# A change to a kernel

A Trainium2 kernel in raw Bass. Each change is traced through the code before it is run; then its result is given, and at the end why.

## The inputs

From the reference program:

~~~python
kernel_name = 'mk_xattn_seq_d1_seqx_r4_086c36'
~~~

The reference program's inputs, by name, type and shape:

~~~text
x: float32 [8, 256, 256]
ctx_1024: float32 [8, 77, 256]
L0_xattn_wq: float32 [256, 256]
L0_xattn_bq: float32 [256]
L0_xattn_wk: float32 [256, 256]
L0_xattn_bk: float32 [256]
L0_xattn_wv: float32 [256, 256]
L0_xattn_bv: float32 [256]
L0_xattn_wo: float32 [256, 256]
L0_xattn_bo: float32 [256]
L0_xattn_ln1_g: float32 [256]
L0_xattn_ln1_b: float32 [256]
L0_xattn_ln2_g: float32 [256]
L0_xattn_ln2_b: float32 [256]
L0_xattn_w1: float32 [256, 1024]
L0_xattn_b1: float32 [1024]
L0_xattn_w2: float32 [1024, 256]
L0_xattn_b2: float32 [256]
~~~

## The kernel

This version passes the check below. Parts that the changes do not touch are left out, as marked.

~~~python
import concourse.bass as bass
from concourse import mybir
from contextlib import ExitStack
def xattn_block_kernel(nc, x, ctx_in, wq, wk, wv, wo, w1, w2, columns, rows, out):
    f32, f16, i32 = mybir.dt.float32, mybir.dt.float16, mybir.dt.int32
    ALU, ACT, AX = mybir.AluOpType, mybir.ActivationFunctionType, mybir.AxisListType
    NBATCH, SQ, E = x.shape
    SK = ctx_in.shape[1]
    F = w1.shape[1]
    H = 16
    HD = E // H
    P = 128
    KT = E // P
    MT = F // P
    PAIRS = NBATCH // 2
    TOK = 2 * SQ
    TT = TOK // P
    NTOK = NBATCH * SQ
    CTOK = NBATCH * SK
    CSTART = [0, 128, 256, 384, CTOK - P]
    CTT = len(CSTART)
    CCH = CTOK // 2
    SK2 = 2 * SK
    NG = H // 2
    FILLS = [(0, 1, 2), (3, 4, 5), (6, 7)]
    NF = len(FILLS) * TT
    EPS = 1e-5
# ... lines 28 to 33 stand in the diff
        pos = slot // 2
        return 2 * ((pos % 2) * 4 + pos // 2) + slot % 2
    x_t = x.rearrange("b s e -> (b s) e").rearrange("(t p) e -> p t e", p=P)
    out_t = out.rearrange("b s e -> (b s) e").rearrange("(t p) e -> p t e", p=P)
    ctx_rows = ctx_in.rearrange("b s e -> (b s) e")
    stack = ExitStack()
    with stack:
        def sb(name, shape, dt):
            return stack.enter_context(nc.sbuf_tensor(name, shape, dt))
        def sem(name):
            return stack.enter_context(nc.semaphore(name))
        x_sb = sb("x_sb", [P, NTOK // P, E], f32)
        shared = sb("shared", [P, H * TOK], f32)
        shared_g = sb("shared_g", [P, MT * TOK], f32)
# ... lines 48 to 52 left out
        c_sb = in_shared(f32, CTT * E, "p (t e) -> p t e", e=E)
        wraw = {n: in_shared(f32, KT * E, "p (c n) -> p c n", n=E) for n in ("q", "k", "v")}
        wraw["o"] = sb("raw_o", [P, KT, E], f32)
        wraw["1"] = shared_g[:, 0:KT * F].rearrange("p (c n) -> p c n", n=F)
        wraw["2"] = shared_g[:, KT * F:KT * F + MT * E].rearrange("p (c n) -> p c n", n=E)
        wp = {n: sb(f"parts_{n}", [P, 2] + list(wraw[n].shape[1:]), f16) for n in wraw}
        cols = sb("cols", [P, 6 * KT + MT], f32)
        lng = {1: cols[:, 0:KT], 2: cols[:, 2 * KT:3 * KT]}
        lnb = {1: cols[:, KT:2 * KT], 2: cols[:, 3 * KT:4 * KT]}
        bcol = {"q": cols[:, 4 * KT:5 * KT], "k": cols[:, 5 * KT:6 * KT], "1": cols[:, 6 * KT:6 * KT + MT]}
        brows = sb("brows", [P, 3, E], f32)
        brow = {n: brows[:, j, :] for j, n in enumerate(("v", "o", "2"))}
        lnb1_rep = in_shared(f32, KT * P, "p (c n) -> p c n", n=P)
        bfull = {n: sb(f"bfull_{n}", [P, MT if n == "1" else KT], f32) for n in bcol}
        bscaled = {n: sb(f"bscaled_{n}", [P, KT], f32) for n in ("q", "k")}
        bv_full = sb("bv_full", [P, E], f32)
        bv_scaled = sb("bv_scaled", [P, E], f32)
# ... lines 70 to 74 left out
        scale_up = sb("scale_up", [P, 6], f32)
# ... lines 76 to 80 left out
        COL = {"q": 0, "k": 1, "v": 2, "1": 3, "o": 4, "2": 5}
# ... lines 82 to 87 left out
        c_hat = in_shared(f32, CTT * E, "p (t e) -> p t e", e=E)
        c_parts = in_shared(f16, CTT * E, "p (a t e) -> p a t e", a=2, e=E)
# ... lines 90 to 94 left out
        v_all = sb("v_all", [SK, NBATCH, E], f32)
        k_cur = sb("k_cur", [P, H, SK2], f16)
        v_cur = sb("v_cur", [SK, 2, H, 32], f32)
        x_hat = sb("x_hat", [P, TT, E], f32)
        x_parts = sb("x_parts", [P, 2, TT, E], f16)
# ... lines 100 to 109 left out
        o_nat = sb("o_nat", [P, TT, E], f32)
        o_parts = sb("o_parts", [P, 2, TT, E], f16)
        onT = sb("onT", [P, 2, KT, TOK], f16)
        x_res = sb("x_res", [P, TT, E], f32)
        x1 = sb("x1", [P, TT, E], f32)
        x1_res = sb("x1_res", [P, TT, E], f32)
        y_hat = sb("y_hat", [P, TT, E], f32)
        y_parts = sb("y_parts", [P, 2, TT, E], f16)
        yT = sb("yT", [P, 2, KT, TOK], f16)
        g_full = sb("g_full", [P, 2, TOK], f32)
        g_parts = shared_g[:, :].bitcast(f16).rearrange("p (a m n) -> p a m n", a=2, m=MT)
        g_hi, g_lo = g_parts[:, 0], g_parts[:, 1]
# ... lines 122 to 128 stand in the diff
        def half16(b):
            return bank[:, b, :].bitcast(f16)
        def transposed(half, first=4):
            return half16(first + half).rearrange("p (a k n) -> p a k n", a=2, k=KT)
        ld_c = [sem(f"ld_c{i}") for i in range(2)]
        ld_x = [sem(f"ld_x{i}") for i in range(PAIRS)]
        ld_w = {n: sem(f"ld_w{n}") for n in wraw}
        ld_cols, ld_rows = sem("ld_cols"), sem("ld_rows")
        pool_const = sem("pool_const")
        consts_ready = sem("consts_ready")
        lnb_rep_ready = sem("lnb_rep_ready")
        ln_step = {n: sem(f"ln_step_{n}") for n in ("c", "1", "rest", "2")}
        hat_ready = {n: sem(f"hat_ready_{n}") for n in ("c", "1", "2")}
        hi_ready = {n: sem(f"hi_ready_{n}") for n in ("c", "1", "2", "o")}
        rest_ready = sem("rest_ready")
# ... lines 144 to 146 left out
        bias_mm = {"a": sem("bias_mm_a"), "b": sem("bias_mm_b")}
        gained = {"a": sem("gained_a_ready"), "b": sem("gained_b_ready")}
# ... lines 149 to 151 left out
        scales_ready = {"a": sem("scales_ready_a"), "b": sem("scales_ready_b")}
        whi_ready = {n: sem(f"whi_{n}") for n in wraw}
        wlo_ready = {n: sem(f"wlo_{n}") for n in wraw}
        k_mm, khi_ready, klo_ready = sem("k_mm"), sem("khi_ready"), sem("klo_ready")
# ... lines 156 to 179 left out
        def _(sp):
            for i, (lo, hi) in enumerate(((0, 4), (4, 5))):
# ... lines 182 to 184 left out
            for n, w in (("k", wk), ("v", wv), ("q", wq)):
                sp.dma_start(wraw[n][:, :, :], w.rearrange("(c p) n -> p c n", p=P)).then_inc(ld_w[n], 16)
            sp.dma_start(x_sb[:, 0:TT, :], x_t[:, 0:TT, :]).then_inc(ld_x[0], 16)
            sp.dma_start(wraw["1"][:, :, :], w1.rearrange("(c p) n -> p c n", p=P)).then_inc(ld_w["1"], 16)
            for hh in range(2):
                for c1 in range(2):
                    src = wo.rearrange("(c k h r) n -> c h r k n", c=2, k=2, h=2)[c1, hh]
                    at = hh * 64 + c1 * 32
                    sp.dma_start(wraw["o"][at:at + 32, :, :], src).then_inc(ld_w["o"], 16)
            sp.dma_start(wraw["2"][:, :, :], w2.rearrange("(c p) n -> p c n", p=P)).then_inc(ld_w["2"], 16)
            for i in range(1, PAIRS):
                sp.dma_start(x_sb[:, i * TT:(i + 1) * TT, :], x_t[:, i * TT:(i + 1) * TT, :]).then_inc(ld_x[i], 16)
# ... lines 197 to 210 left out
            def store(f, t0, t1):
                for t in range(t0, t1):
                    sp.wait_ge(out_ready, f * TT + t + 1)
                    sp.dma_start(out_t[:, bass.ds(f * TT + t, 1), :], x1_res[:, t:t + 1, :]).then_inc(out_stored, 16)
            pack_q(0)
            pack_q(1)
            with sp.Fori(0, PAIRS - 2) as i:
# ... lines 218 to 220 left out
            store(PAIRS - 2, 0, TT)
            store(PAIRS - 1, 0, TT)
            sp.wait_ge(out_stored, 16 * TT * PAIRS)
        @block.gpsimd
        def _(pool):
            made = [0]
            def const_step(ins):
                made[0] += 1
                ins.then_inc(pool_const, 1)
# ... lines 230 to 240 left out
            for first in (0, 16):
                const_step(pool.affine_select(out=selector[96:128, :], in_=selector[96:128, :],
                                              compare_op=ALU.not_equal, fill=SEL, base=-first,
# ... lines 244 to 247 left out
            def share_magnitudes(g):
                pool.wait_ge(amax_ready[g], 6 if g == "a" else 4)
                pool.partition_all_reduce(amax_all[g][:, :], amax[g][:, :], P,
                                          bass.bass_isa.ReduceOp.max).then_inc(amax_shared[g], 1)
                pool.wait_ge(amax_shared[g], 1)
            def copy_v(a):
                wait(pool, pv_done, a * 4)
                pool.tensor_copy(v_cur[:, :, :, 0:HD],
                                 v_all[:, bass.ds(2 * a, 2), :].rearrange("p b (h d) -> p b h d", h=H))\
# ... lines 257 to 260 left out
                pool.tensor_tensor(x_res[:, :, :], x_sb[:, bass.ds(a * TT, TT), :],
                                   brow["o"][:, None, :].broadcast_to([P, TT, E]), ALU.add).then_inc(xres_ready, 1)
                pool.wait_ge(xres_ready, a + 1)
            def x1_with_bias(a):
                pool.wait_ge(x1_ready, a * TT + TT)
                wait(pool, out_stored, a * TT * 16)
                pool.tensor_tensor(x1_res[:, :, :], x1[:, :, :],
                                   brow["2"][:, None, :].broadcast_to([P, TT, E]), ALU.add).then_inc(x1res_ready, 1)
                pool.wait_ge(x1res_ready, a + 1)
            def normalise_x(a):
# ... lines 271 to 281 stand in the diff
                pool.tensor_tensor(x_parts[:, 0], x_hat[:, :, :], zero[:, :, None].broadcast_to([P, TT, E]), ALU.add)\
                    .then_inc(hi_ready["1"], 1)
                pool.wait_ge(hi_ready["1"], a + 1)
                pool.tensor_tensor(x_parts[:, 1], x_hat[:, :, :], x_parts[:, 0], ALU.subtract)\
                    .then_inc(lo_ready["1"], 1)
                pool.wait_ge(lo_ready["1"], a + 1)
            share_magnitudes("a")
            share_magnitudes("b")
            for b in range(NBATCH // 2):
                pool.wait_ge(v_copied, b + 1)
                pool.tensor_tensor(v_all[:, 2 * b:2 * b + 2, :], v_all[:, 2 * b:2 * b + 2, :],
                                   bv_scaled[0:SK, None, :].broadcast_to([SK, 2, E]), ALU.add).then_inc(v_ready, 1)
                pool.wait_ge(v_ready, b + 1)
            pool.wait_ge(ld_rows, 16)
            for i in range(PAIRS):
                pool.wait_ge(ld_x[i], 16)
# ... lines 298 to 302 left out
            with pool.Fori(0, PAIRS - 3) as i:
# ... lines 304 to 306 left out
            x1_with_bias(PAIRS - 2)
            x1_with_bias(PAIRS - 1)
        @block.scalar
        def _(act):
            def hi_part(n, a, src, dst):
                act.wait_ge(hat_ready[n], a + 1)
                act.activation(dst[:, 0], src[:, :, :], ACT.Copy).then_inc(hi_ready[n], 1)
            act.dma_start(cols[:, :], columns).then_inc(ld_cols, 16)
            act.dma_start(brows[:, :, :], rows.partition_broadcast(P)).then_inc(ld_rows, 16)
            act.wait_ge(pool_const, CONSTS)
            act.activation(k_cur[96:128, :, :], selector[96:128, :, None].broadcast_to([32, H, SK2]),
                           ACT.Copy).then_inc(consts_ready, 1)
            hi_part("c", 0, c_hat, c_parts)
            def context_hi(t):
                act.wait_ge(cT_done, t + 1)
                act.activation(cT[:, 0, :, t * P:CSTART[t] + P],
# ... lines 323 to 340 stand in the diff
                    act.activation(k_hi[:, h, c * CCH:(c + 1) * CCH], bank[:, K_BANKS[2 * h + c], 0:CCH], ACT.Identity,
# ... lines 342 to 356 stand in the diff
                    b0 = 2 * (s % 2)
                    act.activation(probs[:, 2 * s:2 * s + 2, :], bank[0:SK, b0:b0 + 2, :], ACT.Exp,
                                   scale=sc_exp[0:SK, :]).then_inc(exp_done, 1)
            def copy_o(a, g):
                act.wait_ge(pv_done, 4 * a + g + 1)
                act.activation(oT[:, g, :], bank[:, 4 + g % 2, :], ACT.Copy).then_inc(oT_ready, 1)
            def back(a):
                for t in range(TT):
                    act.wait_ge(onat_ready, TT * a + t + 1)
                    act.activation(o_parts[:, 0, t, :], o_nat[:, t, :], ACT.Copy).then_inc(hi_ready["o"], 1)
                act.wait_ge(onT_done, 2 * a + 1)
                act.activation(onT[:, :, :, 0:SQ], transposed(0), ACT.Copy).then_inc(onT_first, 1)
            def split_y(a):
                for t in range(TT):
                    act.wait_ge(hat_ready["2"], TT * a + t + 1)
                    act.activation(y_parts[:, 0, t, :], y_hat[:, t, :], ACT.Copy).then_inc(hi_ready["2"], 1)
            def copy_yT(f):
                act.wait_ge(yT_done, 2 * f + 1)
                act.activation(yT[:, :, :, 0:SQ], transposed(0), ACT.Copy).then_inc(yT_first, 1)
            def gelus(f, m0, m1):
                for m in range(m0, m1):
                    act.wait_ge(f1_done, f * MT + m + 1)
                    if m >= 2:
                        act.wait_ge(glo_ready, f * MT + m - 1)
                    act.activation(g_full[:, m % 2, :], bank[:, 6 + m % 2, :], ACT.Gelu,
                                   bias=bfull["1"][:, m:m + 1], scale=scale_dn[:, 3:4]).then_inc(gelu_done, 1)
                    act.wait_ge(gelu_done, f * MT + m + 1)
                    act.activation(g_hi[:, m, :], g_full[:, m % 2, :], ACT.Copy, scale=scale_up[:, 3:4])\
                        .then_inc(ghi_ready, 1)
            def pair(a, mlp=True, nxt=True):
                if mlp:
                    gelus(a - 1, 0, MT)
                first = 2 if mlp else 5
                exps(a, 0, first)
                if nxt:
                    queries_hi(a + 1, 0)
                exps(a, first, first + 1)
                if nxt:
                    queries_hi(a + 1, 1)
                exps(a, first + 1, 6)
                copy_o(a, 0)
                exps(a, 6, 8)
                for g in range(1, 4):
                    copy_o(a, g)
                back(a)
                split_y(a)
# ... lines 403 to 416 stand in the diff
                pair(i + 1)
            pair(PAIRS - 1, nxt=False)
            gelus(PAIRS - 1, 0, MT)
        @block.vector
        def _(dve):
            def row_stats(n, t, src):
                dve.bn_stats(ln_buf[n]["st"][:, t, :], src).then_inc(ln_step[n], 1)
            def inv_std(n, a, tiles, between=None):
                b = ln_buf[n]
                steps = tiles + 10 + 3 * NEWTON
                at = a * steps
                k = tiles
                between = dict(between or {})
                def results(more):
                    nonlocal k
                    if k - tiles in between:
                        between.pop(k - tiles)()
                    dve.wait_ge(ln_step[n], at + k)
                    k += more
                def vec(x):
                    return b[x][:, :]
                results(3)
                mean_e, mean_o = b["st"][:, :, 1], b["st"][:, :, 4]
                dve.tensor_tensor(vec("b"), mean_e, mean_o, ALU.subtract).then_inc(ln_step[n], 1)
                dve.tensor_tensor(vec("c"), b["st"][:, :, 2], b["st"][:, :, 5], ALU.add).then_inc(ln_step[n], 1)
                dve.tensor_tensor(vec("a"), mean_e, mean_o, ALU.add).then_inc(ln_step[n], 1)
                results(3)
                dve.tensor_tensor(vec("h"), vec("b"), vec("b"), ALU.mult).then_inc(ln_step[n], 1)
                dve.tensor_scalar(vec("y"), vec("c"), 1.0 / E, EPS, ALU.mult, ALU.add).then_inc(ln_step[n], 1)
                dve.tensor_scalar(vec("mean"), vec("a"), 0.5, None, ALU.mult).then_inc(ln_step[n], 1)
                results(1)
                dve.scalar_tensor_tensor(vec("v"), vec("h"), 0.25, vec("y"), ALU.mult, ALU.add)\
                    .then_inc(ln_step[n], 1)
                results(2)
                dve.tensor_scalar(vec("h").bitcast(i32), vec("v").bitcast(i32), 1, None,
                                  ALU.logical_shift_right).then_inc(ln_step[n], 1)
                dve.tensor_scalar(vec("c"), vec("v"), -0.5, None, ALU.mult).then_inc(ln_step[n], 1)
                results(1)
                dve.tensor_scalar(vec("y").bitcast(i32), vec("h").bitcast(i32), -1.0, RSQRT_SEED,
                                  ALU.mult, ALU.add).then_inc(ln_step[n], 1)
                for _ in range(NEWTON):
                    results(1)
                    dve.tensor_tensor(vec("a"), vec("y"), vec("y"), ALU.mult).then_inc(ln_step[n], 1)
                    results(1)
                    dve.tensor_tensor(vec("b"), vec("a"), vec("c"), ALU.mult).then_inc(ln_step[n], 1)
                    results(1)
                    dve.scalar_tensor_tensor(vec("y"), vec("b"), 1.5, vec("y"), ALU.add, ALU.mult)\
                        .then_inc(ln_step[n], 1)
                results(0)
                assert k == steps and not between, (k, steps, between)
            def normalised(n, t, src, hat):
                b = ln_buf[n]
                return dve.tensor_scalar(hat[:, t, :], src, b["mean"][:, t:t + 1], b["y"][:, t:t + 1],
                                         ALU.subtract, ALU.mult)
            def all_normalised(n, src, tiles, hat):
                for t in range(tiles):
                    ins = normalised(n, t, src(t), hat)
                ins.then_inc(hat_ready[n], 1)
            def lo_part(n, a, src, dst):
                dve.wait_ge(hi_ready[n], a + 1)
                dve.tensor_tensor(dst[:, 1], src[:, :, :], dst[:, 0], ALU.subtract).then_inc(lo_ready[n], 1)
            def gain(n, products):
                dve.wait_ge(bias_mm["a"], products)
                for c in range(KT):
                    dve.tensor_scalar(wraw[n][:, c, :], wraw[n][:, c, :], lng[1][:, c:c + 1], None, ALU.mult)\
                        .then_inc(gained["a"], 1)
            def magnitude(col, group, src, axis):
                dve.tensor_reduce(amax[group][:, col:col + 1], src, axis, ALU.max, apply_absolute_value=True)\
                    .then_inc(amax_ready[group], 1)
            def scales(group, lo, hi, pairs):
# ... lines 487 to 501 left out
                dve.tensor_scalar(scale_dn[:, lo:hi], inv[:, lo:hi], 1.0 / 16, None, ALU.mult).then_inc(s, 1)
                dve.wait_ge(s, k + 3)
                dve.reciprocal(scale_up[:, lo:hi], scale_dn[:, lo:hi]).then_inc(s, 1)
                dve.wait_ge(s, k + 4)
            def weight_lo(n, src):
                dve.wait_ge(whi_ready[n], 1)
                dve.scalar_tensor_tensor(wp[n][:, 1].rearrange("p c n -> p (c n)"),
                                         src.rearrange("p c n -> p (c n)"), scale_up[:, COL[n]:COL[n] + 1],
                                         wp[n][:, 0].rearrange("p c n -> p (c n)"),
                                         ALU.mult, ALU.subtract).then_inc(wlo_ready[n], 1)
            dve.wait_ge(ld_cols, 16)
            dve.tensor_copy(lnb1_rep[:, :, :], lnb[1][:, :, None].broadcast_to([P, KT, P])).then_inc(lnb_rep_ready, 1)
            dve.wait_ge(ld_c[0], 16)
            dve.wait_ge(ld_c[1], 16)
            for t in range(CTT):
                row_stats("c", t, c_sb[:, t, :])
            inv_std("c", 0, CTT, {14: lambda: gain("k", 1)})
            all_normalised("c", lambda t: c_sb[:, t, :], CTT, c_hat)
            gain("v", 2)
            gain("q", 3)
            dve.wait_ge(gained["a"], 3 * KT)
            for n in ("k", "v", "q"):
                magnitude(COL[n], "a", wraw[n][:, :, :], AX.XY)
            dve.tensor_tensor(bfull["q"][:, :], bank[:, 6, 0:KT], bcol["q"][:, :], ALU.add).then_inc(consts_ready, 1)
            dve.tensor_tensor(bfull["k"][:, :], bank[:, 6, KT:2 * KT], bcol["k"][:, :], ALU.add)\
                .then_inc(consts_ready, 1)
            dve.wait_ge(ld_rows, 16)
            dve.tensor_tensor(bv_full[:, :], bank[:, 5, 0:E], brow["v"][:, :], ALU.add).then_inc(consts_ready, 1)
            dve.wait_ge(consts_ready, 4)
            magnitude(3, "a", bfull["q"][:, :], AX.X)
            magnitude(4, "a", bfull["k"][:, :], AX.X)
            magnitude(5, "a", bv_full[:, :], AX.X)
            dve.wait_ge(pool_const, CONSTS)
            for u in range(2):
                dve.tensor_reduce(evenodd[:, u:u + 1], blocks[:, u:8:2], AX.X, ALU.add).then_inc(consts_ready, 1)
            def scales_a():
                scales("a", 0, 3, None)
                for n in ("q", "k"):
                    dve.tensor_scalar(bscaled[n][:, :], bfull[n][:, :], scale_up[:, COL[n]:COL[n] + 1], None, ALU.mult)
                dve.tensor_scalar(bv_scaled[:, :], bv_full[:, :], scale_up[:, 2:3], None, ALU.mult)
                dve.tensor_tensor(sc_exp0[:, :], scale_dn[:, 0:1], scale_dn[:, 1:2], ALU.mult)\
                    .then_inc(scales_ready["a"], 1)
                dve.wait_ge(scales_ready["a"], 1)
                dve.tensor_scalar(sc_exp[:, :], sc_exp0[:, :], float(HD) ** -0.5, None, ALU.mult)\
                    .then_inc(scales_ready["a"], 1)
            def context_lo(t):
                dve.wait_ge(cT_hi, t + 1)
                dve.tensor_copy(cT[:, 1, :, t * P:CSTART[t] + P],
                                half16(t % 4)[:, 2 * P:4 * P].rearrange("p (k n) -> p k n", k=KT)
                                [:, :, t * P - CSTART[t]:]).then_inc(cT_lo, 1)
            lo_part("c", 0, c_hat, c_parts)
            scales_a()
# ... lines 554 to 571 stand in the diff
                dve.wait_ge(khi_ready, kk + 1)
                dve.scalar_tensor_tensor(k_lo[:, h, c * CCH:(c + 1) * CCH], bank[:, K_BANKS[kk], 0:CCH],
                                         bscaled["k"][:, h:h + 1], k_hi[:, h, c * CCH:(c + 1) * CCH],
                                         ALU.add, ALU.subtract).then_inc(klo_ready, 1)
# ... lines 576 to 585 stand in the diff
                    dve.tensor_copy(xT[:, :, :, half * SQ:(half + 1) * SQ], transposed(half, first))\
                        .then_inc(xT_ready, 1)
            def queries_lo(a, h, first=4):
                dve.wait_ge(qhi_ready, a * KT + h + 1)
                dve.scalar_tensor_tensor(q_lo[:, h, :], bank[:, first + h, :], bscaled["q"][:, h:h + 1],
                                         q_hi[:, h, :], ALU.add, ALU.subtract).then_inc(qlo_ready, 1)
            def maxima(a, *fills):
                for fill in fills:
                    t, groups = fill // len(FILLS), FILLS[fill % len(FILLS)]
                    dve.wait_ge(s_done, a * NF + fill + 1)
                    s0, s1 = 2 * groups[0], 2 * groups[-1] + 2
                    dve.tensor_reduce(smax[:, t, s0:s1],
                                      bank[:, fill % 4, 0:(s1 - s0) * SK].rearrange("p (h k) -> p h k", k=SK),
                                      AX.X, ALU.max).then_inc(smax_ready, 1)
            def max_scaled(a):
                dve.wait_ge(smax_ready, (a + 1) * NF)
                dve.tensor_scalar(m_parts[:, :, 0, :], smax[:, :, :], -1.0 / SEL, None, ALU.mult)\
                    .then_inc(mhi_ready, 1)
                dve.wait_ge(mhi_ready, a + 1)
                dve.scalar_tensor_tensor(m_parts[:, :, 1, :], smax[:, :, :], -1.0 / SEL, m_parts[:, :, 0, :],
                                         ALU.mult, ALU.subtract).then_inc(m_ready, 1)
            def max_rows(a):
# ... lines 608 to 610 left out
                for g0, g1 in ((0, 2), (2, NG)):
                    dve.tensor_copy(qpack[96:128, g0:g1, :], mT[96:128, None, :].broadcast_to([32, g1 - g0, TOK]))\
                        .then_inc(m_rows, 1)
            def normalise_o(a, t):
                dve.wait_ge(on_done, TT * a + t + 1)
                o_ps = bank[:, t, :].rearrange("p (s d) -> p s d", d=32)
                dve.reciprocal(rden[:, t, :], o_ps[:, :, HD]).then_inc(rden_ready, 1)
                dve.wait_ge(rden_ready, TT * a + t + 1)
                dve.tensor_tensor(o_nat[:, t, :].rearrange("p (s d) -> p s d", d=HD), o_ps[:, :, 0:HD],
                                  rden[:, t, :, None].broadcast_to([P, H, HD]), ALU.mult).then_inc(onat_ready, 1)
            def o_lo(a, t):
                dve.wait_ge(hi_ready["o"], TT * a + t + 1)
                dve.tensor_tensor(o_parts[:, 1, t, :], o_nat[:, t, :], o_parts[:, 0, t, :], ALU.subtract)\
                    .then_inc(lo_ready["o"], 1)
            def back(a, waiting=None, between=None):
# ... lines 626 to 636 left out
                def x1_stats(t):
                    dve.wait_ge(x1_ready, TT * a + t + 1)
                    row_stats("2", t, x1[:, t, :])
                for t in range(TT):
                    dve.wait_ge(wo_done, TT * a + t + 1)
                    dve.scalar_tensor_tensor(x1[:, t, :], bank[:, t, 0:E], sc_vo[:, :], x_res[:, t, :],
                                             ALU.mult, ALU.add).then_inc(x1_ready, 1)
# ... lines 644 to 646 left out
                inv_std("2", a, TT, between)
                wait(dve, hi_ready["2"], TT * a)
                for t in range(TT):
                    normalised("2", t, x1[:, t, :], y_hat).then_inc(hat_ready["2"], 1)
# ... lines 651 to 653 left out
            def y_lo(a, t):
                dve.wait_ge(hi_ready["2"], TT * a + t + 1)
                dve.tensor_tensor(y_parts[:, 1, t, :], y_hat[:, t, :], y_parts[:, 0, t, :], ALU.subtract)\
# ... lines 657 to 660 left out
            def gelu_lo(f, m):
                dve.wait_ge(ghi_ready, f * MT + m + 1)
                dve.scalar_tensor_tensor(g_lo[:, m, :], g_full[:, m % 2, :], scale_up[:, 3:4], g_hi[:, m, :],
                                         ALU.mult, ALU.subtract).then_inc(glo_ready, 1)
            def outputs(f, t, first=6):
                if t == 0:
                    dve.wait_ge(x1res_ready, f + 1)
                dve.wait_ge(f2_done, f * TT + t + 1)
                dve.scalar_tensor_tensor(x1_res[:, t, :], bank[:, first + (t % 2 if first else t), 0:E], sc_12[:, :], x1_res[:, t, :],
                                         ALU.mult, ALU.add).then_inc(out_ready, 1)
            def mask_k(a):
                wait(dve, st_done, a * NG)
                for u in range(2):
# ... lines 674 to 702 stand in the diff
            dve.wait_ge(scales_ready["b"], 1)
            lo_part("1", 1, x_hat, x_parts)
            weight_lo("o", wraw["o"][:, :, :])
            copy_xT(1)
            queries_lo(1, 0)
# ... lines 708 to 713 stand in the diff
            def pair(a, nxt=True):
                f = a - 1
                maxima(a, *range(7))
                gelu_lo(f, 0)
                maxima(a, 7, 8)
                gelu_lo(f, 1)
                maxima(a, 9, 10)
                gelu_lo(f, 2)
                maxima(a, 11)
# ... lines 723 to 731 left out
                if nxt:
                    queries_lo(a + 1, 0)
                    queries_lo(a + 1, 1)
# ... lines 735 to 740 left out
            with dve.Fori(0, PAIRS - 2) as i:
                pair(i + 1)
            pair(PAIRS - 1, nxt=False)
            for m in range(MT):
                gelu_lo(PAIRS - 1, m)
            for t in range(TT):
                outputs(PAIRS - 1, t, first=0)
        @block.tensor
        def _(pe):
            def split_product(dst, lhs, rhs, tiles):
                terms = [(c, a, b) for c in range(tiles) for a, b in ((0, 0), (0, 1), (1, 0))]
                for n, (c, a, b) in enumerate(terms):
                    mm = pe.matmul(dst, lhs(a, c), rhs(b, c), start=(n == 0), stop=(n == len(terms) - 1))
                return mm
            pe.wait_ge(lnb_rep_ready, 1)
            for n in ("k", "v", "q"):
                pe.wait_ge(ld_w[n], 16)
                if n == "v":
                    for c in range(KT):
                        mm = pe.matmul(bank[:, 5, 0:E], lnb1_rep[:, c, :], wraw["v"][:, c, :],
                                       start=(c == 0), stop=(c == KT - 1))
                else:
                    for h in range(KT):
                        for c in range(KT):
                            at = COL[n] * KT + h
# ... lines 766 to 780 stand in the diff
            for t in range(CTT):
                if t >= 4:
                    pe.wait_ge(cT_lo, t - 3)
                for part in range(2):
                    for c in range(KT):
                        at = (part * KT + c) * P
# ... lines 787 to 792 stand in the diff
                    half = t // 2
                    if tiles == TT or t == 0:
                        pe.wait_ge(hi, a * tiles + t % tiles + 1)
                        pe.wait_ge(lo, a * tiles + t % tiles + 1)
                    for part in range(2):
                        for c in range(KT):
                            at = (t % 2) * P
                            tr = pe.transpose(transposed(half, first)[:, part, c, at:at + P],
                                              parts[:, part, t, c * P:(c + 1) * P], ident16[:, :])
                    if t % 2:
                        tr.then_inc(done, 1)
            def queries(a, first=4):
                pe.wait_ge(xT_ready, 2 * a + 2)
                for h in range(KT):
                    split_product(bank[:, first + h, :], lambda part, k: wp["q"][:, part, k, h * P:(h + 1) * P],
                                  lambda part, k: xT[:, part, k, :], KT).then_inc(q_done, 1)
            pe.wait_ge(wlo_ready["k"], 1)
# ... lines 810 to 817 stand in the diff
            transpose_parts(x_parts, hi_ready["1"], lo_ready["1"], 0, 1, xT_done, first=0)
            pe.wait_ge(wlo_ready["q"], 1)
            queries(0, first=2)
            def values_of(batches):
                for b in batches:
                    mm = split_product(bank[0:SK, 4 + b // 2, (b % 2) * E:(b % 2 + 1) * E],
                                       lambda part, k: cT[:, part, k, b * SK:(b + 1) * SK],
                                       lambda part, k: wp["v"][:, part, k, :], KT)
                    if b % 2:
# ... lines 827 to 832 stand in the diff
                    t, groups = fill // len(FILLS), FILLS[fill % len(FILLS)]
                    kb = t // (TT // 2) * SK
                    if fill == 0:
                        pe.wait_ge(kcur_ready, 2 * a + 2)
                        pe.wait_ge(qpack_ready, (a + 1) * 12 * 16)
                        wait(pe, x1_ready, a * TT)
                    if fill >= 4:
                        pe.wait_ge(smax_ready, a * NF + fill - 3)
                    for u, g in enumerate(groups):
                        mm = pe.matmul(bank[:, fill % 4, u * SK2:(u + 1) * SK2], qpack[0:96, g, t * P:(t + 1) * P],
                                       k_cur[0:96, 2 * g:2 * g + 2, kb:kb + SK], start=True, stop=True)
                    mm.then_inc(s_done, 1)
# ... lines 845 to 850 left out
            def scores_t(a, s):
# ... lines 852 to 857 left out
                for u in range(2):
                    for b in range(2):
                        mm = pe.matmul(bank[0:SK, 2 * (s % 2) + u, b * SQ:(b + 1) * SQ],
                                       k_cur[:, 2 * s + u, b * SK:(b + 1) * SK], qpack[:, s, b * SQ:(b + 1) * SQ],
                                       start=True, stop=True)
                mm.then_inc(st_done, 1)
            def values(a, g):
# ... lines 865 to 869 left out
                for b in range(2):
                    for c in range(4):
                        mm = pe.matmul(bank[32 * c:32 * c + 32, 4 + g % 2, b * SQ:(b + 1) * SQ],
                                       v_cur[:, b, head_of(4 * g + c), :], probs[:, 4 * g + c, b * SQ:(b + 1) * SQ],
                                       start=True, stop=True, tile_position=(0, 32 * c), skip_group_check=True)
                mm.then_inc(pv_done, 1)
            def rows_of_outputs(a):
                pe.wait_ge(exp_done, (a + 1) * NG)
                for groups in ((0, 1, 2), (3,)):
                    pe.wait_ge(oT_ready, 4 * a + groups[-1] + 1)
                    for t in range(TT):
                        for g in groups:
                            tr = pe.transpose(bank[:, t, g * P:(g + 1) * P], oT[:, g, t * P:(t + 1) * P],
# ... lines 883 to 885 left out
            def output_projection(a):
                pe.wait_ge(wlo_ready["o"], 1)
                for t in range(TT):
                    if t % 2 == 0:
                        pe.wait_ge((onT_first, onT_second)[t // 2], a + 1)
                    split_product(bank[:, t, 0:E], lambda part, k: onT[:, part, k, t * P:(t + 1) * P],
                                  lambda part, k: wp["o"][:, part, k, :], KT).then_inc(wo_done, 1)
            def transpose_y(a):
                transpose_parts(y_parts, hi_ready["2"], lo_ready["2"], a, TT, yT_done)
            def hidden(f, m):
# ... lines 896 to 898 left out
                if m >= 2:
                    pe.wait_ge(gelu_done, f * MT + m - 1)
                split_product(bank[:, 6 + m % 2, :], lambda part, k: wp["1"][:, part, k, m * P:(m + 1) * P],
                              lambda part, k: yT[:, part, k, :], KT).then_inc(f1_done, 1)
            def mlp_out(f, t, k0=0, k1=MT, first=6):
                if t == 0 and first:
                    pe.wait_ge(gelu_done, f * MT + MT)
                    pe.wait_ge(glo_ready, f * MT + MT)
                if t >= 2 and k0 == 0 and first:
                    pe.wait_ge(out_ready, f * TT + t - 1)
                terms = [(k, part, wpart) for k in range(k0, k1) for part, wpart in ((0, 0), (0, 1), (1, 0))]
                for k, part, wpart in terms:
                    mm = pe.matmul(bank[:, first + (t % 2 if first else t), 0:E],
                                   (g_hi, g_lo)[part][:, k, t * P:(t + 1) * P], wp["2"][:, wpart, k, :],
                                   start=(k == 0 and (part, wpart) == (0, 0)),
                                   stop=(k == MT - 1 and (part, wpart) == (1, 0)))
                if k1 == MT:
                    mm.then_inc(f2_done, 1)
            def pair(a, mlp=True, nxt=True):
# ... lines 918 to 973 left out
                if mlp:
                    mlp_out(f, 3, 5, MT)
# ... lines 976 to 979 left out
            with pe.Fori(0, PAIRS - 2) as i:
                pair(i + 1)
            pair(PAIRS - 1, nxt=False)
            f = PAIRS - 1
# ... lines 984 to 986 left out
            for m in range(MT):
                if m + 2 < MT:
                    hidden(f, m + 2)
                pe.wait_ge(ghi_ready, f * MT + m + 1)
                pe.wait_ge(glo_ready, f * MT + m + 1)
                for t in range(TT):
                    mlp_out(f, t, m, m + 1, first=0)
# ... lines 994 to 1012 left out
~~~

## The check

Each version is built for the chip and then run in the instruction-level simulator with its race detector on. The run must end, and the outputs must be finite and agree with the reference within bounds. A version can fail by a data race, a semaphore race, a deadlock, NaN or inf, wrong values, a read of memory that it has not written, or a refusal by the build. The simulator fills memory that was never written with NaN and refuses most reads of bytes that still belong to an earlier tile.

## Change 1, to the kernel above

~~~diff
--- before.py
+++ after.py
@@ -28,6 +28,8 @@
     SEL = 32768.0
     RSQRT_SEED = float(0x5F3759DF)
     NEWTON = 3
+    REST = (PAIRS - 2) * TT
+    W1_BIAS = 400
     K_BANKS = (6, 7, 4, 5)
     CONSTS = 13
     def head_of(slot):
@@ -122,7 +124,7 @@
         def ln_buffers(n, w):
             small = {x: sb(f"ln{n}_{x}", [P, w], f32) for x in ("mean", "v", "h", "a", "b", "c", "y")}
             return dict(st=sb(f"ln{n}_st", [P, w, 6], f32), **small)
-        ln_buf = {"rest": ln_buffers("rest", (PAIRS - 1) * TT), "2": ln_buffers("2", TT)}
+        ln_buf = {"rest": ln_buffers("rest", REST), "2": ln_buffers("2", TT)}
         for n, w in (("c", CTT), ("1", TT)):
             ln_buf[n] = {x: t[:, 0:w] if x != "st" else t[:, 0:w, :] for x, t in ln_buf["rest"].items()}
         bank = stack.enter_context(nc.psum_tensor("bank", [P, 8, 512], f32))
@@ -271,11 +273,11 @@
                 pool.wait_ge(hi_ready["1"], a)
                 pool.wait_ge(lo_ready["1"], a)
                 pool.tensor_tensor(x_hat[:, :, :], x_sb[:, bass.ds(a * TT, TT), :],
-                                   ln_buf["rest"]["mean"][:, bass.ds((a - 1) * TT, TT), None].broadcast_to([P, TT, E]),
+                                   ln_buf["rest"]["mean"][:, bass.ds((a - 2) * TT, TT), None].broadcast_to([P, TT, E]),
                                    ALU.subtract).then_inc(centred, 1)
                 pool.wait_ge(centred, a - 1)
                 pool.tensor_tensor(x_hat[:, :, :], x_hat[:, :, :],
-                                   ln_buf["rest"]["y"][:, bass.ds((a - 1) * TT, TT), None].broadcast_to([P, TT, E]),
+                                   ln_buf["rest"]["y"][:, bass.ds((a - 2) * TT, TT), None].broadcast_to([P, TT, E]),
                                    ALU.mult).then_inc(hat_ready["1"], 1)
                 pool.wait_ge(hat_ready["1"], a + 1)
                 pool.wait_ge(xT_done, 2 * a)
@@ -323,18 +325,16 @@
                                half16(t % 4)[:, 0:2 * P].rearrange("p (k n) -> p k n", k=KT)
                                [:, :, t * P - CSTART[t]:], ACT.Copy)\
                     .then_inc(cT_hi, 1)
+            def weight_hi(n):
+                act.activation(wp[n][:, 0], wraw[n][:, :, :], ACT.Copy, scale=scale_up[:, COL[n]:COL[n] + 1])\
+                    .then_inc(whi_ready[n], 1)
+            act.wait_ge(scales_ready["a"], 1)
+            act.wait_ge(gained["a"], 3 * KT)
+            weight_hi("k")
             for t in range(CTT):
                 context_hi(t)
-            act.wait_ge(scales_ready["a"], 1)
-            act.wait_ge(gained["a"], 3 * KT)
-            for n in ("k", "q", "v"):
-                act.activation(wp[n][:, 0], wraw[n][:, :, :], ACT.Copy, scale=scale_up[:, COL[n]:COL[n] + 1])\
-                    .then_inc(whi_ready[n], 1)
-            act.wait_ge(ld_cols, 16)
-            act.wait_ge(bias_mm["b"], 1)
-            for c in range(KT):
-                act.activation(wraw["1"][:, c, :], wraw["1"][:, c, :], ACT.Copy, scale=lng[2][:, c:c + 1])\
-                    .then_inc(gained["b"], 1)
+            weight_hi("q")
+            weight_hi("v")
             for h in range(KT):
                 for c in range(2):
                     act.wait_ge(k_mm, 2 * h + c + 1)
@@ -342,15 +342,17 @@
                                    bias=bscaled["k"][:, h:h + 1]).then_inc(khi_ready, 1)
                     if (h, c) == (0, 0):
                         hi_part("1", 0, x_hat, x_parts)
+            act.wait_ge(ld_cols, 16)
+            act.wait_ge(bias_mm["b"], 1)
+            for c in range(KT):
+                act.activation(wraw["1"][:, c, :], wraw["1"][:, c, :], ACT.Copy, scale=lng[2][:, c:c + 1])\
+                    .then_inc(gained["b"], 1)
             def queries_hi(a, h, first=4):
                 if h == 0:
                     wait(act, qpack_ready, a * 12 * 16)
                 act.wait_ge(q_done, a * KT + h + 1)
                 act.activation(q_hi[:, h, :], bank[:, first + h, :], ACT.Identity, bias=bscaled["q"][:, h:h + 1])\
                     .then_inc(qhi_ready, 1)
-            def weights_b(n):
-                act.activation(wp[n][:, 0], wraw[n][:, :, :], ACT.Copy, scale=scale_up[:, COL[n]:COL[n] + 1])\
-                    .then_inc(whi_ready[n], 1)
             def exps(a, s0, s1):
                 for s in range(s0, s1):
                     act.wait_ge(st_done, a * NG + s + 1)
@@ -403,14 +405,13 @@
                 copy_yT(a)
             queries_hi(0, 0, first=2)
             queries_hi(0, 1, first=2)
-            act.wait_ge(scales_ready["b"], 1)
-            weights_b("o")
             for b in range(NBATCH // 2):
                 act.wait_ge(v_mm, b + 1)
                 act.activation(v_all[:, 2 * b:2 * b + 2, :], bank[0:SK, 4 + b, :].rearrange("p (b n) -> p b n", b=2),
                                ACT.Copy).then_inc(v_copied, 1)
-            for n in ("1", "2"):
-                weights_b(n)
+            act.wait_ge(scales_ready["b"], 1)
+            for n in ("o", "1", "2"):
+                weight_hi(n)
             hi_part("1", 1, x_hat, x_parts)
             pair(0, mlp=False)
             with act.Fori(0, PAIRS - 2) as i:
@@ -554,18 +555,8 @@
             dve.wait_ge(ld_x[0], 16)
             for t in range(TT):
                 row_stats("1", t, x_sb[:, t, :])
-            dve.wait_ge(bias_mm["b"], 1)
-            dve.tensor_tensor(bfull["1"][:, :], bank[:, 7, 0:MT], bcol["1"][:, :], ALU.add).then_inc(consts_ready, 1)
-            for t in range(4):
-                context_lo(t)
-            weight_lo("k", wraw["k"][:, :, :])
-            context_lo(4)
-            for i in range(1, PAIRS):
-                dve.wait_ge(ld_x[i], 16)
-            def rest_stats(t0, t1):
-                for t in range(t0, t1):
-                    row_stats("rest", t, x_sb[:, TT + t, :])
-            inv_std("1", 0, TT, {k: (lambda t=t: rest_stats(t, t + 1)) for t, k in enumerate((6, 9, 11, 13, 15, 17))})
+            inv_std("1", 0, TT, {0: lambda: weight_lo("k", wraw["k"][:, :, :]),
+                                 **{k: (lambda t=t: context_lo(t)) for t, k in enumerate((3, 6, 9, 11, 13))}})
             all_normalised("1", lambda t: x_sb[:, t, :], TT, x_hat)
             def keys_lo(kk):
                 h, c = kk // 2, kk % 2
@@ -576,10 +567,8 @@
             keys_lo(0)
             lo_part("1", 0, x_hat, x_parts)
             weight_lo("q", wraw["q"][:, :, :])
-            dve.wait_ge(consts_ready, 7)
-            magnitude(3, "b", bfull["1"][:, :], AX.X)
-            for kk in range(1, 4):
-                keys_lo(kk)
+            keys_lo(1)
+            keys_lo(2)
             def copy_xT(a, first=4):
                 for half in range(2):
                     dve.wait_ge(xT_done, 2 * a + half + 1)
@@ -674,29 +663,33 @@
                     dve.tensor_scalar(k_cur[0:96, u:H:2, :], kpack[:, :, bass.ds(a * SK2, SK2)],
                                       evenodd[0:96, u:u + 1], None, ALU.mult).then_inc(kcur_ready, 1)
             copy_xT(0, first=0)
+            keys_lo(3)
             weight_lo("v", wraw["v"][:, :, :])
+            dve.wait_ge(bias_mm["b"], 1)
+            dve.tensor_tensor(bfull["1"][:, :], bank[:, 7, W1_BIAS:W1_BIAS + MT], bcol["1"][:, :], ALU.add)\
+                .then_inc(consts_ready, 1)
+            dve.wait_ge(consts_ready, 7)
+            magnitude(3, "b", bfull["1"][:, :], AX.X)
             dve.wait_ge(ld_w["o"], 64)
             magnitude(1, "b", wraw["o"][:, :, :], AX.XY)
+            queries_lo(0, 0, first=2)
+            queries_lo(0, 1, first=2)
             dve.wait_ge(gained["b"], KT)
             magnitude(0, "b", wraw["1"][:, :, :], AX.XY)
-            queries_lo(0, 0, first=2)
-            queries_lo(0, 1, first=2)
             dve.wait_ge(ld_w["2"], 16)
             magnitude(2, "b", wraw["2"][:, :, :], AX.XY)
-            rest_stats(6, (PAIRS - 1) * TT)
+            dve.wait_ge(ld_x[1], 16)
+            for t in range(TT):
+                row_stats("1", t, x_sb[:, TT + t, :])
             dve.wait_ge(kpack_loaded, 12 * 16)
             mask_k(0)
             scales("b", 3, 6, None)
             dve.tensor_tensor(sc_vo[:, :], scale_dn[:, 2:3], scale_dn[:, 4:5], ALU.mult)
             dve.tensor_tensor(sc_12[:, :], scale_dn[:, 3:4], scale_dn[:, 5:6], ALU.mult)\
                 .then_inc(scales_ready["b"], 1)
-            inv_std("rest", 0, (PAIRS - 1) * TT,
+            inv_std("1", 1, TT,
                     {k: (lambda fill=fill: maxima(0, fill)) for fill, k in enumerate((0, 3, 6, 7, 9, 11, 13, 15))})
-            dve.tensor_copy(ln_buf["rest"]["h"][:, :], ln_buf["rest"]["y"][:, :]).then_inc(rest_ready, 1)
-            for t in range(TT):
-                ins = dve.tensor_scalar(x_hat[:, t, :], x_sb[:, TT + t, :], ln_buf["rest"]["mean"][:, t:t + 1],
-                                        ln_buf["rest"]["y"][:, t:t + 1], ALU.subtract, ALU.mult)
-            ins.then_inc(hat_ready["1"], 1)
+            all_normalised("1", lambda t: x_sb[:, TT + t, :], TT, x_hat)
             maxima(0, *range(8, NF))
             max_scaled(0)
             max_rows(0)
@@ -708,6 +701,12 @@
             queries_lo(1, 1)
             weight_lo("1", wraw["1"][:, :, :])
             mask_k(1)
+            for i in range(2, PAIRS):
+                dve.wait_ge(ld_x[i], 16)
+            for t in range(REST):
+                row_stats("rest", t, x_sb[:, 2 * TT + t, :])
+            inv_std("rest", 0, REST)
+            dve.tensor_copy(ln_buf["rest"]["h"][:, :], ln_buf["rest"]["y"][:, :]).then_inc(rest_ready, 1)
             weight_lo("2", wraw["2"][:, :, :])
             back(0)
             copy_yT(0)
@@ -766,15 +765,15 @@
                             mm = pe.matmul(bank[:, 6, at:at + 1], wraw[n][:, c, h * P:(h + 1) * P],
                                            lnb[1][:, c:c + 1], start=(c == 0), stop=(c == KT - 1))
                 mm.then_inc(bias_mm["a"], 1)
-            def w1_bias():
+            def w1_bias(m0, m1):
                 pe.wait_ge(ld_w["1"], 16)
                 pe.wait_ge(ld_cols, 16)
-                for m in range(MT):
+                for m in range(m0, m1):
                     for c in range(KT):
-                        mm = pe.matmul(bank[:, 7, m:m + 1], wraw["1"][:, c, m * P:(m + 1) * P], lnb[2][:, c:c + 1],
-                                       start=(c == 0), stop=(c == KT - 1))
-                mm.then_inc(bias_mm["b"], 1)
-            w1_bias()
+                        mm = pe.matmul(bank[:, 7, W1_BIAS + m:W1_BIAS + m + 1], wraw["1"][:, c, m * P:(m + 1) * P],
+                                       lnb[2][:, c:c + 1], start=(c == 0), stop=(c == KT - 1))
+                return mm
+            w1_bias(0, 6)
             pe.wait_ge(pool_const, 4)
             pe.wait_ge(hi_ready["c"], 1)
             pe.wait_ge(lo_ready["c"], 1)
@@ -787,6 +786,7 @@
                         tr = pe.transpose(half16(t % 4)[:, at:at + P], c_parts[:, part, t, c * P:(c + 1) * P],
                                           ident16[:, :])
                 tr.then_inc(cT_done, 1)
+            w1_bias(6, MT).then_inc(bias_mm["b"], 1)
             pe.wait_ge(cT_lo, CTT)
             def transpose_parts(parts, hi, lo, a, tiles, done, first=4):
                 for t in range(TT):
@@ -810,8 +810,6 @@
             pe.wait_ge(consts_ready, 6)
             for h in range(KT):
                 for c in range(2):
-                    if 2 * h + c == 1:
-                        pe.wait_ge(consts_ready, 7)
                     split_product(bank[:, K_BANKS[2 * h + c], 0:CCH],
                                   lambda part, k: wp["k"][:, part, k, h * P:(h + 1) * P],
                                   lambda part, k: cT[:, part, k, c * CCH:(c + 1) * CCH], KT).then_inc(k_mm, 1)
@@ -827,6 +825,7 @@
                         mm.then_inc(v_mm, 1)
             pe.wait_ge(klo_ready, 2 * KT)
             pe.wait_ge(wlo_ready["v"], 1)
+            pe.wait_ge(consts_ready, 7)
             values_of(range(NBATCH))
             def scores(a, *fills):
                 for fill in fills:
~~~

### Trace

1. The hunks in order.
- Constants `REST = (PAIRS - 2) * TT` and `W1_BIAS = 400`.
- `ln_buf["rest"]` shrinks to `REST` columns; "c" and "1" stay views of it.
- Pool `normalise_x` indexes `(a - 2) * TT`.
- ACT: `weight_hi("k")` moves before `context_hi`; q and v follow it; the w1 gain leaves this place.
- ACT: the w1 gain (`bias_mm["b"]`, `gained["b"]`) now follows the key loop; `weights_b` is removed.
- ACT: the `scales_ready["b"]` wait and hi of "o" move after the v copies.
- DVE: the early `bfull["1"]` read of bank 7 goes; `weight_lo("k")` and `context_lo` move inside `inv_std("1", 0)`.
- DVE: the `consts_ready` 7 wait and `magnitude(3, "b")` go; only `keys_lo(1)` and `keys_lo(2)` run here.
- DVE: `keys_lo(3)` follows `copy_xT(0)`; then comes the read of `bank[:, 7, 400:400+MT]`; pair 1 statistics run under `ln_step["1"]`.
- DVE: the "rest" statistics and `rest_ready` move after `mask_k(1)`.
- PE: `w1_bias(m0, m1)` writes bank 7 from column 400; `w1_bias(0, 6)` runs early.
- PE: `w1_bias(6, MT)` follows the context transposes and increments `bias_mm["b"]`.
- PE: the `consts_ready` 7 wait leaves the key loop.
- PE: that wait now stands before `values_of`.

2. Shapes. `range(2 * KT)` key products over four `K_BANKS` give KT = 2, E = 256, HD = 16. `bank[:, first + h, :]` as the query output gives TOK = 512, TT = 4. `values_of` uses banks `4 + b // 2`, and the wait before it now guards bank 7, which fits NBATCH = 8, PAIRS = 4, REST = 8. A fill of 6·SK columns fits 512, so SK ≤ 85 and CCH = 4·SK ≤ 340. The "c" view needs 5 columns and "1" needs 4; both fit in 8.

3. Does key product 1 destroy the bias in bank 7? It writes `bank[:, 7, 0:CCH]`, at most columns 0 to 339; the bias lies from column 400. The Trainium skill, PSUM page, states that a start matmul clears the written-bits of the whole bank but not the data. Every bias group has reached `stop` earlier in the PE stream, so nothing accumulates there afterwards, and the values survive for DVE. Within `w1_bias`, c = 0 starts and c = 1 accumulates on the same column before the next group starts. With MT of 8 or so, 400 + MT stays under 512.

4. Does the DVE bias read collide in bank 7? The same page says two engines on one bank and quadrant collide even on disjoint columns, reads included.
- PE key product 1 and the ACT read of bank 7: ACT waits `k_mm` ≥ 2 and increments `khi_ready` to 2. DVE `keys_lo(1)` waits `khi_ready` ≥ 2, before the bias read in the DVE stream. Both accesses are complete.
- ACT afterwards reads banks 4, 5 (keys), then 2, 3 (queries). Its read of bank `4 + b` = 7 waits `v_mm` ≥ 4.
- PE between the keys and `values_of` writes banks 0, 1 and 2, 3. `values_of` writes bank 7 only after `pe.wait_ge(consts_ready, 7)`.
- Count: ACT 1, DVE 3, `evenodd` 2 give 6; the bias add is the seventh and only remaining increment.
- `w1_bias(0, 6)` writes bank 7 while DVE reads banks 6 and 5, and `w1_bias(6, MT)` while ACT and DVE read banks 0 to 3. No other engine is in bank 7 then.

5. Do ACT and DVE meet in the context banks? `context_lo(t)` waits `cT_hi` ≥ t + 1. ACT's `context_hi(4)` reads bank 0 after `cT_done` 5, which PE raises after `cT_lo` ≥ 1. Each bank is visited in turn.

6. Keys of `between`. `k - tiles` at successive `results` calls is 0, 3, 6, 7, 9, 10, 11, … 19. Keys 0, 3, 6, 9, 11, 13 and 0, 3, 6, 7, 9, 11, 13, 15 are all met, so the assert holds. `steps` = 4 + 19 = 23. The first round ends `ln_step["1"]` at 23; four `row_stats` give 27 = `at + k` with at = 23; the round ends at 46.

7. Deadlock in the prologue?
- ACT `weight_hi("k")` needs `scales_ready["a"]`, from DVE `scales_a`, which follows `lo_part("c")` and needs only Pool's first share and ACT's earlier `hi_part("c")`.
- DVE `weight_lo("k")` at key 0 then proceeds; `context_lo(0)` releases PE's t = 4; `cT_lo` reaches 5.
- `copy_xT(0)` needs `xT_done`; PE issues those transposes after four key products without any wait on DVE beyond `lo_ready["1"]` 1.
- `keys_lo(3)` needs `khi_ready` 4, from ACT's key loop, which waits only on `k_mm` and `hat_ready["1"]` 1.
- PE waits `klo_ready` 4, `wlo_ready["v"]`, `consts_ready` 7; DVE gives all three before `queries_lo`.
- `gained["b"]` comes from ACT before `queries_hi`; four magnitudes still give `amax_ready["b"]` 4; Pool shares "b" before its v additions.
- ACT's v copies need `v_mm`, which does not depend on `scales_ready["b"]`. The chain has no cycle.

8. In-place gain of `wraw["1"]`. ACT waits `bias_mm["b"]`, attached to the last bias matmul. The Trainium skill, TensorE page, states that matmuls complete in program order, so all reads of the ungained weight are done. The later `weight_hi("1")` waits `scales_ready["b"]`, which follows DVE's `gained["b"]` wait. `weight_hi("q")` and `("v")` sit behind both waits made before `weight_hi("k")`.

9. Aliasing of `ln_buf`. Round two of "1" overwrites `mean` and `y` columns 0 to 3, last read by `all_normalised("1")` of pair 0. `lo_part("1", 0)` waits `hi_ready["1"]` 1, which ACT raises after `hat_ready["1"]` 1, so those reads are finished. The "rest" round overwrites them again after `lo_part("1", 1)`, whose wait on `hi_ready["1"]` 2 closes the same way. The `st` writes follow `results(0)` of the previous round.

10. `x_hat` rewritten for pair 1. Its readers are ACT's hi copy (closed by `hi_ready["1"]` 1) and DVE's `lo_part`; `copy_xT(0)` waits `xT_done`, which PE raises after `lo_ready["1"]` 1. `hat_ready["1"]` reaches 2, as `hi_part("1", 1)` requires. `ld_x[1]` is waited before the first read.

11. Pool indices. Column t of "rest" now describes `x_sb[:, 2 * TT + t]`. For a = 2 the slice is 0:4 (tiles 8 to 11); for a = 3 it is 4:8 (tiles 12 to 15). Both match `x_sb[:, a * TT]`. No printed line waits on `rest_ready`. The increment comes before `back(0)`, and nothing waits on `rest_ready`, so the later increment itself cannot close a cycle.

12. `weight_lo("o")` follows the `scales_ready["b"]` wait and `whi_ready["o"]`; ACT's hi of "o", "1", "2" precede `hi_part("1", 1)`, which `lo_part("1", 1)` awaits. This delays DVE but blocks nothing.

13. Weighing. No printed line shows a race, a cycle or a wrong index. The riskiest new access is the late DVE read of `bank[:, 7, 400:400+MT]` after key product 1 restarted that bank; it is closed by `khi_ready` ≥ 2 before it and `pe.wait_ge(consts_ready, 7)` after it. The forecast is a pass.

Verdict before the run: it passes the check (chance of passing: 82 in 100).

### Result

The version passed the check.

## Why change 1 passed

A near version failed with a data race:

~~~text
PsumBankConflict: PSUM bank conflict (core 0): Activation READ(bank) and the earlier PE WRITE(bank) both use PSUM bank 7, partitions 0-31, and nothing orders them: the earlier instruction is PE instruction #70 and engine Activation is only synchronized with PE instructions through #54.
Prior Instruction I-1682 :  PE Matmult out=[dt.float32@bank_set+3991:[[4096, 128], [1, 1]]] in=[dt.float32@cols_set+7:[[20, 128], [1, 1]], dt.float32@shared_g_set+1920:[[4096, 128], [1, 128]]] start_tensor_calc=False stop_tensor_calc=True tile_size=(128, 128) tile_position=(0, 0)  update:S[bias_mm_b]++1
[cut]
~~~

From that version to this one:

~~~diff
--- before.py
+++ after.py
@@ -787,4 +787,5 @@
                                           ident16[:, :])
                 tr.then_inc(cT_done, 1)
+            w1_bias(6, MT).then_inc(bias_mm["b"], 1)
             pe.wait_ge(cT_lo, CTT)
             def transpose_parts(parts, hi, lo, a, tiles, done, first=4):
@@ -813,5 +814,4 @@
                                   lambda part, k: wp["k"][:, part, k, h * P:(h + 1) * P],
                                   lambda part, k: cT[:, part, k, c * CCH:(c + 1) * CCH], KT).then_inc(k_mm, 1)
-            w1_bias(6, MT).then_inc(bias_mm["b"], 1)
             transpose_parts(x_parts, hi_ready["1"], lo_ready["1"], 0, 1, xT_done, first=0)
             pe.wait_ge(wlo_ready["q"], 1)
~~~

The weak place is PSUM bank 7: the w1 bias sits from column 400, and key product 1 (`K_BANKS[1]` = 7) writes `0:CCH`. The Trainium skill, page "PSUM — Partial Sum Buffer", states that two engines on one bank and quadrant collide even on disjoint columns; the message applies that rule.

The position of `w1_bias(6, MT)` keeps it right. It is issued before the key loop, and matmuls complete in program order (step 8), so `act.wait_ge(k_mm, 2 * h + c + 1)` at value 2 also covers every bias write.

The near version issues it after the key loop. I-1682 is its last matmul: offset 3991 = 7·512 + 400 + 7, so m = 7, and `cols_set+7` is c = 1. Counting PE work, 10 + 12 bias matmuls, 20 transposes and two key products of 6 end at #54; two more products and 4 bias matmuls end at #70. The message cuts the reading instruction, but #54 is the matmul that raises `k_mm` to 2, and the `k_hi` read of bank 7 is the printed Activation read that waits for `k_mm` 2 and for no later PE instruction.

The late DVE bias read is bounded by `bias_mm["b"]` and `khi_ready` 2 before it and by `pe.wait_ge(consts_ready, 7)` after it. A run on a chip: not run.

The trace in hindsight. Steps 3 and 4 decided it: step 3 placed every bias group earlier in the PE stream than key product 1, and step 4 ordered each engine's visit to bank 7. Step 13 named the DVE bias read as the riskiest access; the near version broke instead at the ACT read against `w1_bias(6, MT)`, which step 4 closed in one line.

Step 3 guessed "MT of 8 or so"; the message's row of 20 for `cols` gives 6·2 + MT, so MT = 8. Step 2 inferred NBATCH = 8. Step 7 rested on left-out lines of `scales`; the pass shows no deadlock or race there in the simulator.

To carry over. When a matmul is moved into spare columns of a PSUM bank that another engine reads, check that it is issued before the PE instruction whose semaphore the reader waits on, or after a wait on that reader; disjoint columns of the same bank and quadrant do not separate them.
